# Mask conversion moved from the vector engine to the scalar engine, and the per-tile epilogue moved from GpSimd to the vector engine

A Trainium2 kernel in raw Bass, reviewed for correctness before it was run.

## The reference

~~~python
import numpy as np
import jax
import jax.numpy as jnp
def _softmax(x, axis=-1):
    return jax.nn.softmax(x, axis=axis)
def _gelu(x):
    return jax.nn.gelu(x, approximate=True)
def _silu(x):
    return jax.nn.silu(x)
def _sigmoid(x):
    return jax.nn.sigmoid(x)
def _layernorm(x, axis=-1, eps=1e-05):
    m = jnp.mean(x, axis=axis, keepdims=True)
    v = jnp.var(x, axis=axis, keepdims=True)
    return (x - m) / jnp.sqrt(v + eps)
def _scatter_add(tgt, idx, src, axis=0):
    return tgt.at[idx].add(src)
def _segment_sum(src, seg, n):
    return jax.ops.segment_sum(src, seg, n)
kernel_name = 'mk_adj_preln_d1_adj_r2_3eb7bd'
def setup_inputs(seed: int=0):
    np.random.seed(seed)
    _w = jnp.asarray
    def _rec_inputs():
        import jax
        import jax.numpy as jnp
        _gk = jax.random.key(seed)
        x = -0.0002928 + 1 * jax.random.normal(jax.random.fold_in(_gk, 1), (4096, 256), jnp.float32)
        _w = (1.0 + jnp.arange(4096, dtype=jnp.float32)) ** (-0.5)
        _w = _w / _w.mean()
        _pij = jnp.clip(0.000976562 * _w[:, None] * _w[None, :], 0.0, 1.0)
        _a = jax.random.uniform(jax.random.fold_in(_gk, 2), (4096, 4096)) < _pij
        adj = _a.astype(jnp.int32)
        return (x, adj)
    x, adj = _rec_inputs()
    def _L0_gnn_setup():
        import jax, jax.numpy as jnp
        import numpy as np
        N, D_IN, D_OUT = (4096, 256, 256)
        key = jax.random.key(seed)
        ks = jax.random.split(key, 8)
        scale_in = 1.0 / np.sqrt(D_IN)
        scale_cat = 1.0 / np.sqrt(2 * D_OUT)
        return {'x': jax.random.normal(ks[0], (N, D_IN), dtype=jnp.float32), 'adj': jax.random.randint(ks[1], (N, N), 0, 2, dtype=jnp.int32), 'W_self': jax.random.uniform(ks[2], (D_IN, D_OUT), jnp.float32, -scale_in, scale_in), 'b_self': jax.random.uniform(ks[3], (D_OUT,), jnp.float32, -scale_in, scale_in), 'W_nb': jax.random.uniform(ks[4], (D_IN, D_OUT), jnp.float32, -scale_in, scale_in), 'b_nb': jax.random.uniform(ks[5], (D_OUT,), jnp.float32, -scale_in, scale_in), 'W_comb': jax.random.uniform(ks[6], (2 * D_OUT, D_OUT), jnp.float32, -scale_cat, scale_cat), 'b_comb': jax.random.uniform(ks[7], (D_OUT,), jnp.float32, -scale_cat, scale_cat)}
    _L0_gnn_all = _L0_gnn_setup()
    _L0_gnn_in = {k: v for k, v in _L0_gnn_all.items() if k in ('W_self', 'b_self', 'W_nb', 'b_nb', 'W_comb', 'b_comb')}
    del _L0_gnn_all
    return {'x': x, 'adj': adj, 'L0_gnn_W_self': _L0_gnn_in['W_self'], 'L0_gnn_b_self': _L0_gnn_in['b_self'], 'L0_gnn_W_nb': _L0_gnn_in['W_nb'], 'L0_gnn_b_nb': _L0_gnn_in['b_nb'], 'L0_gnn_W_comb': _L0_gnn_in['W_comb'], 'L0_gnn_b_comb': _L0_gnn_in['b_comb']}
def reference(x, adj, L0_gnn_W_self, L0_gnn_b_self, L0_gnn_W_nb, L0_gnn_b_nb, L0_gnn_W_comb, L0_gnn_b_comb):
    import jax
    import jax.numpy as jnp
    def _L0_gnn_ref(x, adj, W_self, b_self, W_nb, b_nb, W_comb, b_comb):
        import jax, jax.numpy as jnp
        import numpy as np
        N, D_IN, D_OUT = (4096, 256, 256)
        mask = (adj > 0).astype(x.dtype)
        deg = jnp.sum(mask, axis=1, keepdims=True)
        agg = mask @ x / jnp.maximum(deg, 1.0)
        self_f = x @ W_self + b_self
        nb_f = agg @ W_nb + b_nb
        combined = jnp.concatenate([self_f, nb_f], axis=-1)
        out = combined @ W_comb + b_comb
        return jax.nn.relu(out)
    h = jnp.maximum(_layernorm(x, axis=-1), 0.0)
    x = x + _L0_gnn_ref(h, adj, L0_gnn_W_self, L0_gnn_b_self, L0_gnn_W_nb, L0_gnn_b_nb, L0_gnn_W_comb, L0_gnn_b_comb)
    return x
_drawn_inputs = setup_inputs
def setup_inputs(seed=0):
    import zlib
    import numpy as np
    out = dict(_drawn_inputs(seed))
    spreads = {}
    factors = {'L0_gnn_b_self': 5.977, 'L0_gnn_b_nb': 5.284, 'L0_gnn_b_comb': 3.14}
    for name, (base, spread) in spreads.items():
        noise = np.random.default_rng([zlib.crc32(name.encode()), seed]).standard_normal(out[name].shape)
        drawn = base * np.exp(spread * noise) if base else spread * noise
        out[name] = jnp.asarray(drawn.astype(out[name].dtype))
    for name, factor in factors.items():
        out[name] = (out[name] * factor).astype(out[name].dtype)
    return out
~~~

## The kernel before

This version passed the check below.

~~~python
from contextlib import ExitStack
import concourse.bass as bass
from concourse import mybir
ALU = mybir.AluOpType
ACT = mybir.ActivationFunctionType
F32 = mybir.dt.float32
F16 = mybir.dt.float16
I32 = mybir.dt.int32
P = 128
EPS = 1e-5
LIMIT = 1024.0
MAGNITUDE = 0x7FFFFFFF
EXPONENT = 0x7F800000
INVERSE = 254 << 23
TINY = 1e-30
GROUP = 4
BODY = 8
LEVELS = 5
MASKS = 4
RAWS = 2 * MASKS
Z_BANKS = 4
WARM_UP = 10
def gnn_kernel(nc, x, adj_t, w_self_t, w_nb_t, w_comb, b_hidden, b_comb, out):
    N, D = x.shape
    T = N // P
    KC = D // P
    HALF = T * P // 2
    x_dram = x.rearrange("(p t) d -> p t d", p=P)
    out_dram = out.rearrange("(p t) d -> p t d", p=P)
    with ExitStack() as ctx:
        def sb(name, shape, dt):
            return ctx.enter_context(nc.sbuf_tensor(name, shape, dt))
        def psum(name, shape, dt):
            return ctx.enter_context(nc.psum_tensor(name, shape, dt))
        def sem(name):
            return ctx.enter_context(nc.semaphore(name))
        x_sb = sb("x_sb", [P, T, D], F32)
        s_sb = sb("s_sb", [P, T, D], F32)
        z = sb("z", [P, T, 2 * D], F16)
        raw = sb("raw", [P, RAWS, HALF], I32)
        mask = sb("mask", [P, MASKS, 2 * HALF], F16)
        mask_halves = mask[:, :, :].rearrange("p s (e n) -> p (s e) n", e=2)
        w_fold = sb("w_fold", [P, KC, 2 * D], F32)
        unscale = sb("unscale", [P, D], F32)
        bias = sb("bias", [P, D], F32)
        ident = sb("ident", [P, P], F32)
        ones = sb("ones", [P, P], F32)
        ones_column = sb("ones_column", [P, 1], F16)
        h_space = sb("h_space", [P, 4, D], F32)
        h = h_space[:, 0:2, :]
        h_t = h_space[:, 2:4, :].rearrange("p b (c n) -> p b c n", c=KC)
        block_sums = h_space[:, :, :].rearrange("p b n -> p (b n)").bitcast(F16)
        counts = sb("counts", [P, 2, P], F16)
        moments = sb("moments", [P, GROUP, 6], F32)
        mean_sum = sb("mean_sum", [P, GROUP], F32)
        mean_gap = sb("mean_gap", [P, GROUP], F32)
        square_sum = sb("square_sum", [P, GROUP], F32)
        within = sb("within", [P, GROUP], F32)
        between = sb("between", [P, GROUP], F32)
        var_eps = sb("var_eps", [P, GROUP], F32)
        std = sb("std", [P, GROUP], F32)
        r0 = sb("r0", [P, GROUP], F32)
        newton_a = sb("newton_a", [P, GROUP], F32)
        newton_b = sb("newton_b", [P, GROUP], F32)
        rstd = sb("rstd", [P, 2, GROUP], F32)
        shift = sb("shift", [P, 2, GROUP], F32)
        deg = sb("deg", [P, 1], F32)
        rdeg = sb("rdeg", [P, 1], F32)
        low_sum = sb("low_sum", [P, D], F32)
        whole_sum = sb("whole_sum", [P, D], F32)
        pre = sb("pre", [P, D], F32)
        b_cols = sb("b_cols", [P, 2 * KC], F32)
        w_stage = mask[:, MASKS - 1, :].bitcast(F32)
        ws_t = w_stage[:, 0:KC * D].rearrange("p (c n) -> p c n", c=KC)
        wn_t = w_stage[:, KC * D:2 * KC * D].rearrange("p (c n) -> p c n", c=KC)
        wc = w_stage[:, 2 * KC * D:4 * KC * D].rearrange("p (c n) -> p c n", c=2 * KC)
        stage2 = mask[:, MASKS - 2, :].bitcast(F32)
        abs_wn = stage2[:, 0:KC * D].rearrange("p (c n) -> p c n", c=KC)
        b_wide = stage2[:, KC * D:KC * D + 2 * KC * P].rearrange("p (c n) -> p c n", c=2 * KC)
        b_comb_bc = stage2[:, 5 * D:6 * D]
        share = stage2[:, 6 * D:7 * D]
        rescale = stage2[:, 7 * D:8 * D]
        acc = [psum(f"acc{i}", [P, 512], F32) for i in range(2)]
        ps_ht = [psum(f"ps_ht{i}", [P, 512], F32) for i in range(2)]
        ps_zs = [psum(f"ps_zs{i}", [P, 512], F32) for i in range(Z_BANKS)]
        ps_wn, ps_ws = ps_zs[0:KC], ps_zs[KC:2 * KC]
        ps_colsum, ps_bias = acc
        ps_deg = ps_ht
        x_landed = [sem(f"x_landed{i}") for i in range(2)]
        wn_landed = sem("wn_landed")
        ws_landed = sem("ws_landed")
        biases_landed = sem("biases_landed")
        early_landed = [sem(f"early_landed{i}") for i in range(2)]
        raw_landed = [sem(f"raw_landed{i}") for i in range(RAWS)]
        ident_zero = sem("ident_zero")
        ident_ready = sem("ident_ready")
        ones_ready = sem("ones_ready")
        b_wide_ready = sem("b_wide_ready")
        wn_folded = sem("wn_folded")
        ws_folded = sem("ws_folded")
        ws_ready = sem("ws_ready")
        abs_ready = sem("abs_ready")
        colsum_ready = sem("colsum_ready")
        share_ready = sem("share_ready")
        unscale_ready = sem("unscale_ready")
        rescale_ready = sem("rescale_ready")
        bias_summed = sem("bias_summed")
        bias_ready = sem("bias_ready")
        wn_ready = sem("wn_ready")
        moments_ready = sem("moments_ready")
        sums_ready = sem("sums_ready")
        parts_ready = sem("parts_ready")
        var_ready = sem("var_ready")
        std_ready = sem("std_ready")
        r0_ready = sem("r0_ready")
        newton_a_ready = sem("newton_a_ready")
        newton_b_ready = sem("newton_b_ready")
        rstd_ready = sem("rstd_ready")
        shift_ready = sem("shift_ready")
        h_ready = sem("h_ready")
        ht_in_psum = sem("ht_in_psum")
        ht_ready = sem("ht_ready")
        zs_in_psum = sem("zs_in_psum")
        zs_copied = sem("zs_copied")
        zs_taken = sem("zs_taken")
        bias_added = sem("bias_added")
        converted = sem("converted")
        tile_summed = sem("tile_summed")
        counts_step = [sem(f"counts_step{i}") for i in range(LEVELS)]
        deg_ready = sem("deg_ready")
        rdeg_ready = sem("rdeg_ready")
        low_sum_ready = sem("low_sum_ready")
        whole_sum_ready = sem("whole_sum_ready")
        scaled_ready = sem("scaled_ready")
        pre_ready = sem("pre_ready")
        relu_ready = sem("relu_ready")
        out_ready = sem("out_ready")
        stored = sem("stored")
        def row(tensor, t):
            if isinstance(t, int):
                return tensor[:, t, :]
            return tensor[:, bass.ds(t, 1), :].rearrange("p a n -> p (a n)")
        block = ctx.enter_context(nc.Block())
        @block.sync
        def _(sp):
            def load_x(group):
                tiles = slice(group * GROUP, (group + 1) * GROUP)
                sp.dma_start(x_sb[:, tiles, :], x_dram[:, tiles, :]).then_inc(x_landed[group % 2], 16)
            wc_dram = w_comb.rearrange("(c p) n -> p c n", p=P)
            sp.dma_start(wn_t, w_nb_t.rearrange("(c p) n -> p c n", p=P)).then_inc(wn_landed, 16)
            sp.dma_start(wc[:, KC:2 * KC, :], wc_dram[:, KC:2 * KC, :]).then_inc(wn_landed, 16)
            load_x(0)
            sp.dma_start(b_cols[:, :], b_hidden).then_inc(biases_landed, 16)
            sp.dma_start(b_comb_bc, b_comb.broadcast_to([P, D])).then_inc(biases_landed, 16)
            sp.dma_start(ws_t, w_self_t.rearrange("(c p) n -> p c n", p=P)).then_inc(ws_landed, 16)
            sp.dma_start(wc[:, 0:KC, :], wc_dram[:, 0:KC, :]).then_inc(ws_landed, 16)
            load_x(1)
            for group in range(2, T // GROUP):
                sp.wait_ge(x_landed[group % 2], 16 * (group // 2))
                load_x(group)
            for half in range(RAWS):
                if half >= 2:
                    sp.wait_ge(early_landed[half % 2], 16 * (half // 2))
                sp.dma_start(raw[:, half, :], adj_t[half]).then_inc(early_landed[half % 2], 16)
            with sp.Fori(1, T // MASKS) as turn:
                for slot in range(RAWS):
                    sp.wait_ge(converted, turn * RAWS + (slot + 1 - RAWS))
                    sp.dma_start(raw[:, slot, :],
                                 adj_t[bass.ds(turn * RAWS + slot, 1)].rearrange("a p n -> p (a n)")
                                 ).then_inc(raw_landed[slot], 16)
        @block.gpsimd
        def _(pool):
            nc.gpsimd.memset(ident[:], 0.0).then_inc(ident_zero, 1)
            pool.wait_ge(ident_zero, 1)
            nc.gpsimd.affine_select(out=ident[:], in_=ident[:], compare_op=ALU.not_equal, fill=1.0, base=0,
                                    pattern=[[-1, P]], channel_multiplier=1).then_inc(ident_ready, 1)
            pool.wait_ge(ones_ready, 1)
            pool.wait_ge(biases_landed, 2 * 16)
            for c in range(2 * KC):
                last = nc.gpsimd.tensor_scalar(b_wide[:, c, :], ones[:], b_cols[:, c:c + 1], None, ALU.mult)
            last.then_inc(b_wide_ready, 1)
            pool.wait_ge(bias_ready, 1)
            def add_bias(t):
                pool.wait_ge(zs_copied, t + 1)
                nc.gpsimd.tensor_tensor(row(s_sb, t), row(s_sb, t), bias[:], ALU.add).then_inc(bias_added, 1)
            with pool.Fori(0, T) as t:
                add_bias(t)
            pool.wait_ge(bias_added, T)
            with pool.Fori(0, T) as t:
                pool.wait_ge(scaled_ready, t + 1)
                nc.gpsimd.tensor_tensor(pre[:], pre[:], row(s_sb, t), ALU.add).then_inc(pre_ready, 1)
                pool.wait_ge(relu_ready, t + 1)
                nc.gpsimd.tensor_tensor(row(x_sb, t), row(x_sb, t), pre[:], ALU.add).then_inc(out_ready, 1)
        @block.scalar
        def _(act):
            def normalise(t, k):
                pair, q = k // GROUP, k % GROUP
                nc.scalar.activation(h[:, k % 2, :], row(x_sb, t), ACT.Relu, bias=shift[:, pair, q:q + 1],
                                     scale=rstd[:, pair, q:q + 1]).then_inc(h_ready, 1)
            def take_ht(t, b):
                act.wait_ge(ht_in_psum, t + 1)
                nc.scalar.copy(h_t[:, b].rearrange("p c n -> p (c n)"), ps_ht[b][:, 0:D]).then_inc(ht_ready, 1)
            def copy_zs(t, b):
                act.wait_ge(zs_in_psum, t + 1)
                nc.scalar.copy(row(z, t)[:, 0:D], ps_zs[b][:, 0:D])
                nc.scalar.copy(row(s_sb, t), ps_zs[b][:, D:2 * D]).then_inc(zs_copied, 1)
            def deviation(group):
                act.wait_ge(var_ready, group + 1)
                nc.scalar.activation(std[:], var_eps[:], ACT.Sqrt).then_inc(std_ready, 1)
            def step(t, k):
                first = T if not isinstance(t, int) else t
                if k % GROUP == 0:
                    act.wait_ge(shift_ready, t + GROUP)
                if first >= 2:
                    act.wait_ge(ht_in_psum, t - 1)
                normalise(t, k)
                if first >= 3:
                    act.wait_ge(zs_in_psum, t - 2)
                if first >= 1:
                    take_ht(t - 1, (k - 1) % 2)
                if first >= 2:
                    copy_zs(t - 2, (k - 2) % Z_BANKS)
            deviation(0)
            step(0, 0)
            act.wait_ge(ws_folded, 1)
            for c in range(KC):
                last = nc.scalar.copy(w_fold[:, c, D:2 * D], ps_ws[c][:, 0:D])
            last.then_inc(ws_ready, 1)
            step(1, 1)
            step(2, 2)
            deviation(1)
            for t in range(3, BODY - 1):
                step(t, t)
            with act.Fori(1, T // BODY) as turn:
                deviation(turn * 2)
                step(turn * BODY - 1, BODY - 1)
                for k in range(0, 3):
                    step(turn * BODY + k, k)
                deviation(turn * 2 + 1)
                for k in range(3, BODY - 1):
                    step(turn * BODY + k, k)
            step(T - 1, BODY - 1)
            act.wait_ge(zs_in_psum, T - 2)
            take_ht(T - 1, 1)
            copy_zs(T - 2, (T - 2) % Z_BANKS)
            copy_zs(T - 1, (T - 1) % Z_BANKS)
            def finish(t, b):
                act.wait_ge(tile_summed, t + 1)
                nc.scalar.copy(low_sum[:], acc[b][:, D:2 * D]).then_inc(low_sum_ready, 1)
                act.wait_ge(pre_ready, t + 1)
                nc.scalar.activation(pre[:], pre[:], ACT.Relu).then_inc(relu_ready, 1)
            with act.Fori(0, T // MASKS - 1) as turn:
                for k in range(MASKS):
                    finish(turn * MASKS + k, k % 2)
                act.wait_ge(out_ready, (turn + 1) * MASKS)
                act.dma_start(out_dram[:, bass.ds(turn * MASKS, MASKS), :],
                              x_sb[:, bass.ds(turn * MASKS, MASKS), :]).then_inc(stored, 16)
            for t in range(T - MASKS, T):
                finish(t, t % 2)
                act.wait_ge(out_ready, t + 1)
                act.dma_start(out_dram[:, t, :], x_sb[:, t, :]).then_inc(stored, 16)
            act.wait_ge(stored, 16 * (T // MASKS - 1 + MASKS))
        @block.vector
        def _(dve):
            def variance(group):
                for q in range(GROUP):
                    last = nc.vector.bn_stats(moments[:, q, :], row(x_sb, group * GROUP + q))
                last.then_inc(moments_ready, 1)
                dve.wait_ge(moments_ready, group + 1)
                nc.vector.tensor_tensor(mean_sum[:], moments[:, :, 1], moments[:, :, 4], ALU.add)
                nc.vector.tensor_tensor(mean_gap[:], moments[:, :, 1], moments[:, :, 4], ALU.subtract)
                nc.vector.tensor_tensor(square_sum[:], moments[:, :, 2], moments[:, :, 5],
                                        ALU.add).then_inc(sums_ready, 1)
                dve.wait_ge(sums_ready, group + 1)
                nc.vector.tensor_scalar(within[:], square_sum[:], 1.0 / D, EPS, ALU.mult, ALU.add)
                nc.vector.scalar_tensor_tensor(out=between[:], in0=mean_gap[:], scalar=0.25, in1=mean_gap[:],
                                               op0=ALU.mult, op1=ALU.mult).then_inc(parts_ready, 1)
                dve.wait_ge(parts_ready, group + 1)
                nc.vector.tensor_tensor(var_eps[:], within[:], between[:], ALU.add).then_inc(var_ready, 1)
            def normaliser(group, pair, peeled):
                dve.wait_ge(std_ready, group + 1)
                nc.vector.reciprocal(r0[:], std[:]).then_inc(r0_ready, 1)
                dve.wait_ge(r0_ready, group + 1)
                nc.vector.tensor_tensor(newton_a[:], var_eps[:], r0[:], ALU.mult).then_inc(newton_a_ready, 1)
                dve.wait_ge(newton_a_ready, group + 1)
                nc.vector.scalar_tensor_tensor(out=newton_b[:], in0=newton_a[:], scalar=-0.5, in1=r0[:],
                                               op0=ALU.mult, op1=ALU.mult).then_inc(newton_b_ready, 1)
                dve.wait_ge(newton_b_ready, group + 1)
                if not peeled:
                    dve.wait_ge(h_ready, (group - 1) * GROUP)
                nc.vector.scalar_tensor_tensor(out=rstd[:, pair, :], in0=newton_b[:], scalar=1.5, in1=r0[:],
                                               op0=ALU.add, op1=ALU.mult).then_inc(rstd_ready, 1)
                dve.wait_ge(rstd_ready, group + 1)
                nc.vector.scalar_tensor_tensor(out=shift[:, pair, :], in0=mean_sum[:], scalar=-0.5,
                                               in1=rstd[:, pair, :], op0=ALU.mult,
                                               op1=ALU.mult).then_inc(shift_ready, GROUP)
            def low_part(t, b):
                dve.wait_ge(zs_copied, t + 1)
                nc.vector.tensor_tensor(row(z, t)[:, D:2 * D], ps_zs[b][:, 0:D], row(z, t)[:, 0:D],
                                        ALU.subtract).then_inc(zs_taken, 1)
            def to_mask(half):
                nc.vector.tensor_scalar(row(mask_halves, half), row(raw, half), 0, None,
                                        ALU.is_gt).then_inc(converted, 1)
            nc.vector.memset(ones_column[:], 1.0)
            nc.vector.memset(ones[:], 1.0).then_inc(ones_ready, 1)
            dve.wait_ge(x_landed[0], 16)
            variance(0)
            dve.wait_ge(wn_folded, 1)
            for c in range(KC):
                last = nc.vector.tensor_scalar(abs_wn[:, c, :].bitcast(I32), ps_wn[c][:, 0:D].bitcast(I32),
                                               MAGNITUDE, None, ALU.bitwise_and)
            last.then_inc(abs_ready, 1)
            normaliser(0, 0, True)
            dve.wait_ge(colsum_ready, 1)
            nc.vector.tensor_scalar(share, ps_colsum[:, 0:D], TINY, 1.0 / LIMIT,
                                    ALU.max, ALU.mult).then_inc(share_ready, 1)
            dve.wait_ge(share_ready, 1)
            nc.vector.tensor_scalar(unscale[:].bitcast(I32), share.bitcast(I32), EXPONENT, None,
                                    ALU.bitwise_and).then_inc(unscale_ready, 1)
            dve.wait_ge(unscale_ready, 1)
            nc.vector.tensor_scalar(rescale.bitcast(I32), unscale[:].bitcast(I32), -1.0, float(INVERSE),
                                    ALU.mult, ALU.add).then_inc(rescale_ready, 1)
            dve.wait_ge(rescale_ready, 1)
            for c in range(KC):
                last = nc.vector.tensor_tensor(w_fold[:, c, 0:D], ps_wn[c][:, 0:D], rescale, ALU.mult)
            last.then_inc(wn_ready, 1)
            dve.wait_ge(bias_summed, 1)
            nc.vector.tensor_tensor(bias[:], ps_bias[:, 0:D], b_comb_bc, ALU.add).then_inc(bias_ready, 1)
            dve.wait_ge(x_landed[1], 16)
            variance(1)
            normaliser(1, 1, True)
            for t in range(0, GROUP - 1):
                low_part(t, t % Z_BANKS)
            dve.wait_ge(early_landed[0], 16)
            to_mask(0)
            with dve.Fori(1, T // BODY) as turn:
                dve.wait_ge(x_landed[0], turn * 16 + 16)
                variance(turn * 2)
                normaliser(turn * 2, 0, False)
                dve.wait_ge(early_landed[1], turn * 16)
                to_mask(turn * 2 - 1)
                for t in range(-GROUP - 1, -1):
                    low_part(turn * BODY + t, t % Z_BANKS)
                dve.wait_ge(x_landed[1], turn * 16 + 16)
                variance(turn * 2 + 1)
                normaliser(turn * 2 + 1, 1, False)
                dve.wait_ge(early_landed[0], turn * 16 + 16)
                to_mask(turn * 2)
                for t in range(-1, GROUP - 1):
                    low_part(turn * BODY + t, t % Z_BANKS)
            for t in range(T - GROUP - 1, T):
                low_part(t, t % Z_BANKS)
            dve.wait_ge(early_landed[1], 16 * RAWS // 2)
            to_mask(RAWS - 1)
            def count(t, k):
                for level in range(LEVELS):
                    width = HALF >> level
                    if level == 0:
                        left, right = mask[:, k, 0:HALF], mask[:, k, HALF:2 * HALF]
                    else:
                        dve.wait_ge(counts_step[level - 1], t + 1)
                        left, right = block_sums[:, 0:width], block_sums[:, width:2 * width]
                    target = block_sums[:, 0:width] if level < LEVELS - 1 else counts[:, k % 2, :]
                    nc.vector.tensor_tensor(target, left, right, ALU.add).then_inc(counts_step[level], 1)
            def finish(t, b):
                dve.wait_ge(tile_summed, t + 1)
                nc.vector.tensor_scalar(deg[:], ps_deg[b][:, 0:1], 1.0, None, ALU.max).then_inc(deg_ready, 1)
                dve.wait_ge(low_sum_ready, t + 1)
                nc.vector.tensor_tensor(whole_sum[:], acc[b][:, 0:D], low_sum[:], ALU.add).then_inc(whole_sum_ready, 1)
                dve.wait_ge(deg_ready, t + 1)
                nc.vector.reciprocal(rdeg[:], deg[:]).then_inc(rdeg_ready, 1)
                dve.wait_ge(rdeg_ready, t + 1)
                dve.wait_ge(whole_sum_ready, t + 1)
                if not isinstance(t, int) or t > 0:
                    dve.wait_ge(out_ready, t)
                nc.vector.scalar_tensor_tensor(out=pre[:], in0=whole_sum[:], scalar=rdeg[:], in1=unscale[:],
                                               op0=ALU.mult, op1=ALU.mult).then_inc(scaled_ready, 1)
            def replace(turn, k):
                for slot in (2 * k, 2 * k + 1):
                    dve.wait_ge(raw_landed[slot], turn * 16 + 16)
                    to_mask(slot)
            def main_turn(turn, last):
                for k in range(MASKS):
                    t = turn * MASKS + k
                    count(t, k)
                    finish(t, k % 2)
                    if not last:
                        replace(turn, k)
            main_turn(0, False)
            with dve.Fori(1, T // MASKS - 1) as turn:
                main_turn(turn, False)
            main_turn(T // MASKS - 1, True)
        @block.tensor
        def _(pe):
            pe.wait_ge(ones_ready, 1)
            for _ in range(WARM_UP):
                nc.tensor.matmul(ps_bias[:, 0:P], ones[:], ones[:], start=True, stop=True)
            def fold(w_t, offset, target, c):
                for m in range(KC):
                    last = nc.tensor.matmul(target[c][:, 0:D], w_t[:, m, c * P:(c + 1) * P], wc[:, offset + m, :],
                                            start=(m == 0), stop=(m == KC - 1))
                return last
            pe.wait_ge(wn_landed, 2 * 16)
            for c in range(KC):
                last = fold(wn_t, KC, ps_wn, c)
            last.then_inc(wn_folded, 1)
            pe.wait_ge(ws_landed, 2 * 16)
            fold(ws_t, 0, ps_ws, 0)
            pe.wait_ge(abs_ready, 1)
            for c in range(KC):
                last = nc.tensor.matmul(ps_colsum[:, 0:D], ones[:], abs_wn[:, c, :],
                                        start=(c == 0), stop=(c == KC - 1))
            last.then_inc(colsum_ready, 1)
            fold(ws_t, 0, ps_ws, 1).then_inc(ws_folded, 1)
            pe.wait_ge(b_wide_ready, 1)
            for c in range(2 * KC):
                last = nc.tensor.matmul(ps_bias[:, 0:D], b_wide[:, c, :], wc[:, c, :],
                                        start=(c == 0), stop=(c == 2 * KC - 1))
            last.then_inc(bias_summed, 1)
            pe.wait_ge(ident_ready, 1)
            def transpose_h(t, b):
                pe.wait_ge(h_ready, t + 1)
                for c in range(KC):
                    last = nc.tensor.transpose(ps_ht[b][:, c * P:(c + 1) * P], h[:, b, c * P:(c + 1) * P], ident[:])
                last.then_inc(ht_in_psum, 1)
            def products(t, b, bank):
                pe.wait_ge(ht_ready, t + 1)
                for c in range(KC):
                    last = nc.tensor.matmul(ps_zs[bank][:, :], h_t[:, b, c, :], w_fold[:, c, :],
                                            start=(c == 0), stop=(c == KC - 1))
                last.then_inc(zs_in_psum, 1)
            def project(turn):
                peeled = isinstance(turn, int)
                for k in range(BODY):
                    t = turn * BODY + k
                    if not peeled or k >= 2:
                        pe.wait_ge(ht_ready, t - 1)
                    transpose_h(t, k % 2)
                    if peeled and k == 1:
                        pe.wait_ge(wn_ready, 1)
                        pe.wait_ge(ws_ready, 1)
                    if not peeled or k > Z_BANKS:
                        pe.wait_ge(zs_taken, t - Z_BANKS)
                    if not peeled or k >= 1:
                        products(t - 1, (k - 1) % 2, (k - 1) % Z_BANKS)
            project(0)
            with pe.Fori(1, T // BODY) as turn:
                project(turn)
            pe.wait_ge(zs_taken, T - Z_BANKS)
            products(T - 1, 1, (T - 1) % Z_BANKS)
            def sum_tile(t, k):
                peeled = isinstance(t, int)
                b = k % 2
                if not peeled or k >= 2:
                    pe.wait_ge(scaled_ready, t - 1)
                for j in range(T):
                    if j % (T // 2) == 0:
                        pe.wait_ge(converted, t * 2 + (1 + j // (T // 2)))
                    if peeled and k == 0 and j >= T - GROUP - 1:
                        pe.wait_ge(zs_taken, j + 1)
                    last = nc.tensor.matmul(acc[b][:, :], mask[:, k, j * P:(j + 1) * P], z[:, j, :],
                                            start=(j == 0), stop=(j == T - 1))
                pe.wait_ge(counts_step[LEVELS - 1], t + 1)
                nc.tensor.matmul(ps_deg[b][:, 0:1], counts[:, b, :], ones_column[:],
                                 start=True, stop=True).then_inc(tile_summed, 1)
            for k in range(MASKS):
                sum_tile(k, k)
            with pe.Fori(1, T // MASKS) as turn:
                for k in range(MASKS):
                    sum_tile(turn * MASKS + k, k)
def kernel(x, adj, L0_gnn_W_self, L0_gnn_b_self, L0_gnn_W_nb, L0_gnn_b_nb, L0_gnn_W_comb, L0_gnn_b_comb):
    import numpy as np
    import concourse.bacc as bacc
    from concourse.bass_utils import run_bass_kernel_spmd
    x, adj = np.asarray(x), np.asarray(adj)
    N, D = x.shape
    T, KC = N // P, D // P
    adj_t = adj.reshape(P, T, P, 2, T // 2).transpose(1, 3, 2, 4, 0).reshape(2 * T, P, N // 2)
    columns = [np.asarray(b).reshape(KC, P).T for b in (L0_gnn_b_self, L0_gnn_b_nb)]
    arrays = {
        "x": x,
        "adj_t": adj_t,
        "w_self_t": np.asarray(L0_gnn_W_self).T,
        "w_nb_t": np.asarray(L0_gnn_W_nb).T,
        "w_comb": np.asarray(L0_gnn_W_comb),
        "b_hidden": np.concatenate(columns, axis=1),
        "b_comb": np.asarray(L0_gnn_b_comb).reshape(1, D),
    }
    arrays = {name: np.ascontiguousarray(a) for name, a in arrays.items()}
    nc = bacc.Bacc("TRN2", target_bir_lowering=False, num_devices=1)
    ins = [nc.dram_tensor(name, a.shape, mybir.dt.from_np(a.dtype), kind="ExternalInput").ap()
           for name, a in arrays.items()]
    out = nc.dram_tensor("out", (N, D), F32, kind="ExternalOutput").ap()
    gnn_kernel(nc, *ins, out)
    return run_bass_kernel_spmd(nc, [arrays], core_ids=[0]).results[0]["out"]
~~~

## The change

The change rebalances the aggregation phase. ScalarE now turns later raw adjacency halves into fp16 masks with a steep sigmoid, `sigmoid(64*a - 32)`, which rounds to exactly 0 or 1. VectorE, freed of that work, finishes each tile itself: it scales the sum, adds the biased self term, and applies relu and the residual in one `scalar_tensor_tensor`. GpSimd only adds the bias to `s_sb` during projection, so the per-tile hops between VectorE, GpSimd and ScalarE disappear.

~~~diff
--- before.py
+++ after.py
@@ -17,8 +17,9 @@
 BODY = 8
 LEVELS = 5
 MASKS = 4
 RAWS = 2 * MASKS
+STEEP = 32.0
 Z_BANKS = 4
 WARM_UP = 10
 def gnn_kernel(nc, x, adj_t, w_self_t, w_nb_t, w_comb, b_hidden, b_comb, out):
     N, D = x.shape
@@ -67,9 +68,11 @@
         deg = sb("deg", [P, 1], F32)
         rdeg = sb("rdeg", [P, 1], F32)
         low_sum = sb("low_sum", [P, D], F32)
         whole_sum = sb("whole_sum", [P, D], F32)
+        scaled = sb("scaled", [P, D], F32)
         pre = sb("pre", [P, D], F32)
+        steep_bias = sb("steep_bias", [P, 1], F32)
         b_cols = sb("b_cols", [P, 2 * KC], F32)
         w_stage = mask[:, MASKS - 1, :].bitcast(F32)
         ws_t = w_stage[:, 0:KC * D].rearrange("p (c n) -> p c n", c=KC)
         wn_t = w_stage[:, KC * D:2 * KC * D].rearrange("p (c n) -> p c n", c=KC)
@@ -91,8 +94,9 @@
         ws_landed = sem("ws_landed")
         biases_landed = sem("biases_landed")
         early_landed = [sem(f"early_landed{i}") for i in range(2)]
         raw_landed = [sem(f"raw_landed{i}") for i in range(RAWS)]
+        steep_bias_ready = sem("steep_bias_ready")
         ident_zero = sem("ident_zero")
         ident_ready = sem("ident_ready")
         ones_ready = sem("ones_ready")
         b_wide_ready = sem("b_wide_ready")
@@ -132,9 +136,8 @@
         low_sum_ready = sem("low_sum_ready")
         whole_sum_ready = sem("whole_sum_ready")
         scaled_ready = sem("scaled_ready")
         pre_ready = sem("pre_ready")
-        relu_ready = sem("relu_ready")
         out_ready = sem("out_ready")
         stored = sem("stored")
         def row(tensor, t):
             if isinstance(t, int):
@@ -169,8 +172,9 @@
                                  adj_t[bass.ds(turn * RAWS + slot, 1)].rearrange("a p n -> p (a n)")
                                  ).then_inc(raw_landed[slot], 16)
         @block.gpsimd
         def _(pool):
+            nc.gpsimd.memset(steep_bias[:], -STEEP).then_inc(steep_bias_ready, 1)
             nc.gpsimd.memset(ident[:], 0.0).then_inc(ident_zero, 1)
             pool.wait_ge(ident_zero, 1)
             nc.gpsimd.affine_select(out=ident[:], in_=ident[:], compare_op=ALU.not_equal, fill=1.0, base=0,
                                     pattern=[[-1, P]], channel_multiplier=1).then_inc(ident_ready, 1)
@@ -184,14 +188,8 @@
                 pool.wait_ge(zs_copied, t + 1)
                 nc.gpsimd.tensor_tensor(row(s_sb, t), row(s_sb, t), bias[:], ALU.add).then_inc(bias_added, 1)
             with pool.Fori(0, T) as t:
                 add_bias(t)
-            pool.wait_ge(bias_added, T)
-            with pool.Fori(0, T) as t:
-                pool.wait_ge(scaled_ready, t + 1)
-                nc.gpsimd.tensor_tensor(pre[:], pre[:], row(s_sb, t), ALU.add).then_inc(pre_ready, 1)
-                pool.wait_ge(relu_ready, t + 1)
-                nc.gpsimd.tensor_tensor(row(x_sb, t), row(x_sb, t), pre[:], ALU.add).then_inc(out_ready, 1)
         @block.scalar
         def _(act):
             def normalise(t, k):
                 pair, q = k // GROUP, k % GROUP
@@ -243,21 +241,26 @@
             act.wait_ge(zs_in_psum, T - 2)
             take_ht(T - 1, 1)
             copy_zs(T - 2, (T - 2) % Z_BANKS)
             copy_zs(T - 1, (T - 1) % Z_BANKS)
-            def finish(t, b):
+            def take_low_sum(t, b):
                 act.wait_ge(tile_summed, t + 1)
                 nc.scalar.copy(low_sum[:], acc[b][:, D:2 * D]).then_inc(low_sum_ready, 1)
-                act.wait_ge(pre_ready, t + 1)
-                nc.scalar.activation(pre[:], pre[:], ACT.Relu).then_inc(relu_ready, 1)
+            def to_mask(turn, k):
+                for slot in (2 * k, 2 * k + 1):
+                    act.wait_ge(raw_landed[slot], turn * 16 + 16)
+                    nc.scalar.activation(mask_halves[:, slot, :], raw[:, slot, :], ACT.Sigmoid, bias=steep_bias[:],
+                                         scale=2 * STEEP).then_inc(converted, 1)
+            act.wait_ge(steep_bias_ready, 1)
             with act.Fori(0, T // MASKS - 1) as turn:
                 for k in range(MASKS):
-                    finish(turn * MASKS + k, k % 2)
+                    take_low_sum(turn * MASKS + k, k % 2)
+                    to_mask(turn, k)
                 act.wait_ge(out_ready, (turn + 1) * MASKS)
                 act.dma_start(out_dram[:, bass.ds(turn * MASKS, MASKS), :],
                               x_sb[:, bass.ds(turn * MASKS, MASKS), :]).then_inc(stored, 16)
             for t in range(T - MASKS, T):
-                finish(t, t % 2)
+                take_low_sum(t, t % 2)
                 act.wait_ge(out_ready, t + 1)
                 act.dma_start(out_dram[:, t, :], x_sb[:, t, :]).then_inc(stored, 16)
             act.wait_ge(stored, 16 * (T // MASKS - 1 + MASKS))
         @block.vector
@@ -352,8 +355,9 @@
                 low_part(t, t % Z_BANKS)
             dve.wait_ge(early_landed[1], 16 * RAWS // 2)
             to_mask(RAWS - 1)
             def count(t, k):
+                dve.wait_ge(converted, t * 2 + 2)
                 for level in range(LEVELS):
                     width = HALF >> level
                     if level == 0:
                         left, right = mask[:, k, 0:HALF], mask[:, k, HALF:2 * HALF]
@@ -370,27 +374,19 @@
                 dve.wait_ge(deg_ready, t + 1)
                 nc.vector.reciprocal(rdeg[:], deg[:]).then_inc(rdeg_ready, 1)
                 dve.wait_ge(rdeg_ready, t + 1)
                 dve.wait_ge(whole_sum_ready, t + 1)
-                if not isinstance(t, int) or t > 0:
-                    dve.wait_ge(out_ready, t)
-                nc.vector.scalar_tensor_tensor(out=pre[:], in0=whole_sum[:], scalar=rdeg[:], in1=unscale[:],
+                nc.vector.scalar_tensor_tensor(out=scaled[:], in0=whole_sum[:], scalar=rdeg[:], in1=unscale[:],
                                                op0=ALU.mult, op1=ALU.mult).then_inc(scaled_ready, 1)
-            def replace(turn, k):
-                for slot in (2 * k, 2 * k + 1):
-                    dve.wait_ge(raw_landed[slot], turn * 16 + 16)
-                    to_mask(slot)
-            def main_turn(turn, last):
+                dve.wait_ge(scaled_ready, t + 1)
+                nc.vector.tensor_tensor(pre[:], scaled[:], row(s_sb, t), ALU.add).then_inc(pre_ready, 1)
+                dve.wait_ge(pre_ready, t + 1)
+                nc.vector.scalar_tensor_tensor(out=row(x_sb, t), in0=pre[:], scalar=0.0, in1=row(x_sb, t),
+                                               op0=ALU.max, op1=ALU.add).then_inc(out_ready, 1)
+            with dve.Fori(0, T // MASKS) as turn:
                 for k in range(MASKS):
-                    t = turn * MASKS + k
-                    count(t, k)
-                    finish(t, k % 2)
-                    if not last:
-                        replace(turn, k)
-            main_turn(0, False)
-            with dve.Fori(1, T // MASKS - 1) as turn:
-                main_turn(turn, False)
-            main_turn(T // MASKS - 1, True)
+                    count(turn * MASKS + k, k)
+                    finish(turn * MASKS + k, k % 2)
         @block.tensor
         def _(pe):
             pe.wait_ge(ones_ready, 1)
             for _ in range(WARM_UP):
~~~

## The check

The check is the build for the chip, then a run in the instruction-level simulator with its race detector on. The run must end, and the outputs must be finite and agree with the reference within bounds. The ways it can end:

A. it passes
B. a data race: two accesses to the same memory (SBUF, PSUM or DRAM) that nothing orders, a PSUM bank conflict among them
C. a semaphore race: a wait that different increments can meet, or an increment or clear that is not ordered with a wait and can change what the wait sees
D. deadlock or hang: instructions wait on each other for ever, whether the build finds the cycle, the simulator stops, or the run times out
E. NaN or inf turns up in an output or on the way
F. wrong values: finite, but they differ from the reference by more than the check allows
G. a read of memory that was never written or still holds another tile's data, or an access out of bounds
H. the build refuses the kernel: no space, an operand or instruction that the hardware rules do not allow, or a check of the builder such as low-precision accumulation
I. the chip stops the program with an error

## The review, before the run

**`s_sb`, the place that deserves the least trust.** There are two writers. ScalarE fills row t in `copy_zs`, which increments `zs_copied`. GpSimd then rewrites the same row in place: `nc.gpsimd.tensor_tensor(row(s_sb, t), row(s_sb, t), bias[:], ALU.add).then_inc(bias_added, 1)`.

The old reader was GpSimd itself, behind `pool.wait_ge(bias_added, T)`. The new reader is VectorE: `nc.vector.tensor_tensor(pre[:], scaled[:], row(s_sb, t), ALU.add)`. The old wait is deleted and no engine now waits on `bias_added`.

These waits that VectorE passes before that read were checked for a path back to GpSimd:
- `tile_summed` comes from PE, which waits on `converted`, `zs_taken`, `counts_step` and `scaled_ready`.
- `low_sum_ready` comes from ScalarE after `tile_summed`.
- `deg_ready`, `rdeg_ready`, `whole_sum_ready` and `scaled_ready` are VectorE's own.
- `converted` comes from VectorE and ScalarE.
- `zs_copied` covers ScalarE's write only; it is what releases GpSimd's add, not what follows it.

The last GpSimd increments that reach another engine are `b_wide_ready`, `ident_ready` and `steep_bias_ready`, all issued before the bias loop. All 32 row updates are therefore unordered with VectorE's 32 reads.

By time the adds probably finish first. The add for row 31 starts just after `zs_copied` reaches 32, while row 31 is read many microseconds later. Values would likely be right, but no semaphore proves it. A `dve.wait_ge(bias_added, t + 1)` before the read would close it.

**`low_sum`.** ScalarE overwrites it for t after `tile_summed >= t+1`. That needs `counts_step[4] >= t+1`, and `count(t)` follows VectorE's `finish(t-1)`, which waited on `whole_sum_ready`. Safe without the old `pre_ready` wait.

**`mask` reuse.** ScalarE writes slot k after `tile_summed >= t+1`, which follows both PE's 32 matmuls and the VectorE count of that slot. New readers wait: PE on `converted >= 2t+1` and `2t+2`, VectorE on `2t+2`. Safe.

**`converted`.** VectorE makes 8 increments, then ScalarE makes 7×8 = 56, for 64 in all. The last PE wait, for t=31, is 64. ScalarE's first increment follows `tile_summed >= 1`, which follows `count(0)`, issued after all eight VectorE conversions. The two producers are therefore ordered.

**`raw`.** SP at turn 2, slot s waits for 9+s, exactly ScalarE's conversion of that slot in its turn 0. ScalarE's turns 0..6 match SP's turns 1..7, and `raw_landed` reaches `turn*16+16`. Safe.

**Progress.** Before waiting on `out_ready >= 4*(turn+1)`, ScalarE has issued all four low sums and eight conversions. PE and VectorE can finish those tiles, so there is no cycle.

**PSUM.** VectorE reads `acc[b]` only after `low_sum_ready`, so the two readers do not share a bank at once. PE reuses the bank after `scaled_ready >= t-1`. Safe.

**`scaled`, `pre`, `x_sb`.** Each VectorE read-after-write has its own wait. The output DMA waits on `out_ready`. Safe.

**Numerics.** sigmoid(-32) is about 1e-14, which becomes 0 in fp16; sigmoid(32) rounds to 1. `max(pre, 0) + x` equals relu plus residual. `steep_bias` is written before `steep_bias_ready`, which ScalarE waits on.

**SBUF space.** The large tensors now take 212,480 bytes per partition, including 1,024 for `scaled`. The small ones add about 350 unpadded, so about 212,830 against about 208 KiB. It fits without padding. Rounding each small tensor to 32 bytes would make about 213,120, so a build refusal is the second suspicion.

Chances: A 5%, B 80%, C 3%, D 1%, E 1%, F 2%, G 1%, H 6%, I 1%.

Forecast: B.

## The result

The version was refused by the build.

~~~text
AssertionError: ran out of SBUF while allocating tensor pre (dt.float32[128, 256]); need 1024B, have 800B (base=228544, top=229344)
  line 490, in kernel: gnn_kernel(nc, *ins, out)
  line 73, in gnn_kernel: pre = sb("pre", [P, D], F32)
  line 33, in sb: return ctx.enter_context(nc.sbuf_tensor(name, shape, dt))
~~~

## The repair

A later version passed the same check. Against the failing version:

~~~diff
--- before.py
+++ after.py
@@ -52,6 +52,8 @@
         h_t = h_space[:, 2:4, :].rearrange("p b (c n) -> p b c n", c=KC)
         block_sums = h_space[:, :, :].rearrange("p b n -> p (b n)").bitcast(F16)
         counts = sb("counts", [P, 2, P], F16)
+        low_sum, whole_sum = w_fold[:, 0, 0:D], w_fold[:, 0, D:2 * D]
+        scaled, pre = w_fold[:, 1, 0:D], w_fold[:, 1, D:2 * D]
         moments = sb("moments", [P, GROUP, 6], F32)
         mean_sum = sb("mean_sum", [P, GROUP], F32)
         mean_gap = sb("mean_gap", [P, GROUP], F32)
@@ -67,10 +69,6 @@
         shift = sb("shift", [P, 2, GROUP], F32)
         deg = sb("deg", [P, 1], F32)
         rdeg = sb("rdeg", [P, 1], F32)
-        low_sum = sb("low_sum", [P, D], F32)
-        whole_sum = sb("whole_sum", [P, D], F32)
-        scaled = sb("scaled", [P, D], F32)
-        pre = sb("pre", [P, D], F32)
         steep_bias = sb("steep_bias", [P, 1], F32)
         b_cols = sb("b_cols", [P, 2 * KC], F32)
         w_stage = mask[:, MASKS - 1, :].bitcast(F32)
@@ -244,7 +242,7 @@
             copy_zs(T - 1, (T - 1) % Z_BANKS)
             def take_low_sum(t, b):
                 act.wait_ge(tile_summed, t + 1)
-                nc.scalar.copy(low_sum[:], acc[b][:, D:2 * D]).then_inc(low_sum_ready, 1)
+                nc.scalar.copy(low_sum, acc[b][:, D:2 * D]).then_inc(low_sum_ready, 1)
             def to_mask(turn, k):
                 for slot in (2 * k, 2 * k + 1):
                     act.wait_ge(raw_landed[slot], turn * 16 + 16)
@@ -370,18 +368,19 @@
                 dve.wait_ge(tile_summed, t + 1)
                 nc.vector.tensor_scalar(deg[:], ps_deg[b][:, 0:1], 1.0, None, ALU.max).then_inc(deg_ready, 1)
                 dve.wait_ge(low_sum_ready, t + 1)
-                nc.vector.tensor_tensor(whole_sum[:], acc[b][:, 0:D], low_sum[:], ALU.add).then_inc(whole_sum_ready, 1)
+                nc.vector.tensor_tensor(whole_sum, acc[b][:, 0:D], low_sum, ALU.add).then_inc(whole_sum_ready, 1)
                 dve.wait_ge(deg_ready, t + 1)
                 nc.vector.reciprocal(rdeg[:], deg[:]).then_inc(rdeg_ready, 1)
                 dve.wait_ge(rdeg_ready, t + 1)
                 dve.wait_ge(whole_sum_ready, t + 1)
-                nc.vector.scalar_tensor_tensor(out=scaled[:], in0=whole_sum[:], scalar=rdeg[:], in1=unscale[:],
+                nc.vector.scalar_tensor_tensor(out=scaled, in0=whole_sum, scalar=rdeg[:], in1=unscale[:],
                                                op0=ALU.mult, op1=ALU.mult).then_inc(scaled_ready, 1)
                 dve.wait_ge(scaled_ready, t + 1)
-                nc.vector.tensor_tensor(pre[:], scaled[:], row(s_sb, t), ALU.add).then_inc(pre_ready, 1)
+                nc.vector.tensor_tensor(pre, scaled, row(s_sb, t), ALU.add).then_inc(pre_ready, 1)
                 dve.wait_ge(pre_ready, t + 1)
-                nc.vector.scalar_tensor_tensor(out=row(x_sb, t), in0=pre[:], scalar=0.0, in1=row(x_sb, t),
+                nc.vector.scalar_tensor_tensor(out=row(x_sb, t), in0=pre, scalar=0.0, in1=row(x_sb, t),
                                                op0=ALU.max, op1=ALU.add).then_inc(out_ready, 1)
+            dve.wait_ge(bias_added, T)
             with dve.Fori(0, T // MASKS) as turn:
                 for k in range(MASKS):
                     count(turn * MASKS + k, k)
~~~

## Which parts matter

Each of these was run through the same check:

- the repair without its part at lines 247 to 247 (from `nc.scalar.copy(low_sum[:], acc[b][:, D:2 * D]).then_inc(low_sum_ready,`) of the failing version: passed the check
- the repair without its part at lines 373 to 373 (from `nc.vector.tensor_tensor(whole_sum[:], acc[b][:, 0:D], low_sum[:], ALU.`) of the failing version: passed the check
- the repair without its part at lines 378 to 385 (from `nc.vector.scalar_tensor_tensor(out=scaled[:], in0=whole_sum[:], scalar`) of the failing version: failed with a data race ("RaceCondition: Single-core race (core 0) / READ(s_sb) without proper synchronization with prior op WRITE(s_sb) which is Pool instruction #13, but this READ is only synchronized with Pool instructions through #12. / Prior Instruction I-194 :  PL TensorTensor out=[dt.float32@s_sb_set:R[Pool_tmp_199][[8192, 128], [1, 256]]] in=[dt.float32@s_sb_set:R[Pool_tmp_199][[8192, 128], [1, 256]], dt.float32@bias_set:[[256, 128], [1, 256]]] op=AluOpType.add  update:S[bias_added]++1")
- only the part of the repair at lines 55 to 55 (from `moments = sb("moments", [P, GROUP, 6], F32)`) of the failing version: was refused by the build, as before
- only the part of the repair at lines 247 to 247 (from `nc.scalar.copy(low_sum[:], acc[b][:, D:2 * D]).then_inc(low_sum_ready,`) of the failing version: was refused by the build, as before
- only the part of the repair at lines 373 to 373 (from `nc.vector.tensor_tensor(whole_sum[:], acc[b][:, 0:D], low_sum[:], ALU.`) of the failing version: was refused by the build, as before

## Why

**Fault: the kernel asks for more SBUF per partition than the allocator has left.** The change adds `scaled = sb("scaled", [P, D], F32)`, which is 256 × 4 = 1,024 B per partition, directly before `pre`. It also adds `steep_bias` after `pre`.

The message gives base=228544 and top=229344 when `pre` is requested. The difference is 800 B, and `pre` needs 1,024 B, so it is 224 B short. Without `scaled` the base would have been 227,520. `pre` would then have fitted and left 800 B for `b_cols`, which agrees with the earlier version passing. `scaled` alone is enough to cause the refusal; the build never reaches `steep_bias`.

**Where the bytes went.**
- The large tensors before `moments` sum to 208,384 B: four of 32,768 (`x_sb`, `s_sb`, `z`, `mask`), 65,536 for `raw`, 4,096 each for `w_fold` and `h_space`, 1,024 each for `unscale` and `bias`, and 512 each for `ident`, `ones` and `counts`.
- `low_sum`, `whole_sum` and `scaled` add 3,072 B.
- The small tensors before `pre` are 330 B as declared, or 576 B if each is rounded up to 32 B.

The rounded total is 212,032 B, which puts the first tensor at 228,544 − 212,032 = 16,512, or 16 KiB + 128. The unrounded total would give a start of 16,758. Rounding to 32 B therefore fits the message, but no output prints the rounding or the start address. On that reading 212,832 B are usable. The earlier version took 212,064 B, leaving 768 B, and the change adds 1,024 + 32 B.

**The repair.** It deletes four `sb(...)` calls and makes `low_sum`, `whole_sum`, `scaled` and `pre` views of `w_fold`. The four 1,024 B pieces exactly fill its 4,096 B.

This cures the shortage rather than silencing a check, because `w_fold` is dead by then. Its last readers are the matmuls of `products(T - 1, ...)`. The new writers all wait on `tile_summed`, which PE raises only after `sum_tile` has waited for every `zs_taken`.

The inserted aliases alone were refused as before, since the old `sb` calls still run and rebind the names. The deletion alone was not run.

**Other parts.** Dropping `[:]` from the `low_sum` copy and from the `whole_sum` add is not needed: the repair passed with each of the two left out in turn.

The part at lines 378 to 385 is needed, but for a second fault. Without it the space problem is gone and the run stops at a race: `READ(s_sb)` against the GpSimd add that updates `bias_added`. The line in that part that addresses this is `dve.wait_ge(bias_added, T)`; the others only drop `[:]`. The wait was not run on its own. The failing version therefore held a data race behind the build refusal.

## On a chip

No program came out of the build, so this fault cannot do harm on a chip. The limit is real, since the SBUF page of the Trainium skill gives 224 KiB (229,376 B) active per partition with unbacked addresses above, and the printed top lies 32 B below that. The declared bytes alone, about 212,830, are under the 208 KiB that page calls usable, so the refusal also rests on the allocator's rounding and reserves.

## The review in hindsight

The review forecast a race on `s_sb`. That race is real: the repair without lines 378 to 385 fails on exactly that read. It is not the first failure, because allocation comes before any simulation.

The step that went wrong is letting the forecast rest on "It fits without padding", which is true as written. The review compared an unrounded 212,830 B with about 208 KiB, a margin under 0.1%, and treated rounding as a remote case at 6%. It even computed 213,120 B for 32-byte rounding, which exceeds its own limit, and did not pursue it.

The code shows that no rounding at all was unlikely. `ones_column` is 2 B per partition and is followed by the fp32 `h_space`, while the Trainium skill's SBUF page requires an fp32 operand to start at a multiple of 4. Some rounding was therefore needed, and a unit of 32 B would enlarge fourteen other tensors, of 4 or 16 B each. The unit itself was not visible in the code. A margin under 0.1% that turned on it still deserved far more weight, especially as the build is the earlier check.

## What to carry to other kernels

When a change adds an SBUF tensor to a nearly full kernel, add up the bytes per partition with each small tensor rounded up, and take a margin of a few hundred bytes as too close to call before the build. Before adding a scratch tensor, look for one that is dead in that phase and check which semaphores put its last read and its last write before the new write. A build refusal can hide later faults: when work moves to another engine, check that the ordering the old engine had with its own earlier writes is replaced by a wait.
